# A change to a kernel

A Trainium2 kernel in raw Bass for eight cores. Each change is traced through the code before it is run; then its result is given, and at the end why.

## The inputs

From the reference program:

~~~python
kernel_name = 'mk_sandwich_d1_jaxref_1024_69ee8c'
def setup_inputs(seed: int = 0):
    np.random.seed(seed)
    _w = jnp.asarray
    def _L0_attn_setup():
        import jax, jax.numpy as jnp
        import numpy as np
        B, S, D = (1, 4096, 1024)
        H, W = (16, 512)
        HD = D // H
        key = jax.random.key(seed)
        k1, k2, k3 = jax.random.split(key, 3)
        x = jax.random.normal(k1, (B, S, D), dtype=jnp.float32)
        w_qkv = jax.random.normal(k2, (D, 3 * D), dtype=jnp.float32) * 0.02
        w_out = jax.random.normal(k3, (D, D), dtype=jnp.float32) * 0.02
        return {'x': x, 'w_qkv': w_qkv, 'w_out': w_out}
    _L0_attn_in = _L0_attn_setup()
    def _L0_ffn_setup():
        import jax, jax.numpy as jnp
        import numpy as np
        B, S, D = (1, 2048, 1024)
        I = 2048
        E = 8
        K = 2
        LIMIT = 7.0
        ALPHA = 1.702
        EPS = 1e-05
        def _swiglu(h):
            x_glu = jnp.minimum(h[..., ::2], LIMIT)
            x_lin = jnp.clip(h[..., 1::2], -LIMIT, LIMIT)
            return x_glu * jax.nn.sigmoid(ALPHA * x_glu) * (x_lin + 1.0)
        def _moe(t, gate_w, gate_b, mlp1_w, mlp1_b, mlp2_w, mlp2_b):
            T = t.shape[0]
            logits = t @ gate_w + gate_b
            top_v, top_i = jax.lax.top_k(logits, K)
            probs = jax.nn.softmax(top_v, axis=-1)
            w = jnp.zeros((T, E), t.dtype).at[jnp.arange(T)[:, None], top_i].set(probs)
            def body(acc, ew):
                w1, b1, w2, b2, we = ew
                h = _swiglu(t @ w1 + b1)
                y = h @ w2 + b2
                return (acc + we[:, None] * y, None)
            acc0 = jnp.zeros((T, t.shape[1]), t.dtype)
            acc, _ = jax.lax.scan(body, acc0, (mlp1_w, mlp1_b, mlp2_w, mlp2_b, w.T))
            return acc
        key = jax.random.key(seed)
        ks = jax.random.split(key, 4)
        s = 0.02
        return {'x': jax.random.normal(ks[0], (B, S, D), jnp.float32), 'norm_scale': jnp.ones((D,), jnp.float32), 'gate_w': jax.random.normal(ks[1], (D, E), jnp.float32) * s, 'gate_b': jnp.zeros((E,), jnp.float32), 'mlp1_w': jax.random.normal(ks[2], (E, D, 2 * I), jnp.float32) * s, 'mlp1_b': jnp.zeros((E, 2 * I), jnp.float32), 'mlp2_w': jax.random.normal(ks[3], (E, I, D), jnp.float32) * s, 'mlp2_b': jnp.zeros((E, D), jnp.float32)}
    _L0_ffn_in = _L0_ffn_setup()
    _d = {
        "L0_attn_x": _L0_attn_in["x"],
        "L0_attn_w_qkv": _L0_attn_in["w_qkv"],
        "L0_attn_w_out": _L0_attn_in["w_out"],
        "L0_ffn_norm_scale": _L0_ffn_in["norm_scale"],
        "L0_ffn_gate_w": _L0_ffn_in["gate_w"],
        "L0_ffn_gate_b": _L0_ffn_in["gate_b"],
        "L0_ffn_mlp1_w": _L0_ffn_in["mlp1_w"],
        "L0_ffn_mlp1_b": _L0_ffn_in["mlp1_b"],
        "L0_ffn_mlp2_w": _L0_ffn_in["mlp2_w"],
        "L0_ffn_mlp2_b": _L0_ffn_in["mlp2_b"],
    }
    _x0 = _d["L0_attn_x"]
    _d["L0_attn_x"] = jax.random.normal(jax.random.fold_in(jax.random.key(seed), 1), (8, 2048, 1024), dtype=_x0.dtype)
    del _x0
    return _d
~~~

## The kernel

This version passes the check below. Parts that the changes do not touch are left out, as marked.

~~~python
import numpy as np
import concourse.bass as bass
import concourse.mybir as mybir
from concourse.bass_utils import run_bass_kernel_spmd
from concourse.alu_op_type import AluOpType as OP
from contextlib import ExitStack
F32 = mybir.dt.float32
BF16 = mybir.dt.bfloat16
I32 = mybir.dt.int32
AF = mybir.ActivationFunctionType
AX = mybir.AxisListType
S, D, H, HD, W = 2048, 1024, 16, 64, 512
C = S // W
NT = S // 128
KC = D // 128
E, IH = 8, 2048
HC = IH // 128
NP = 8
WR = KC * 512 + 2 * D
B = 256
NB = 23
assert NB == E + (2 * S - 1) // B
SKIP = 1 << 20
SB_END = 229344
QE = 4
QT = 24
QB = [2, 1, 2, 1, 1, 1]
assert QT + sum(QB) == QE * E
EPS, ALPHA, LIMIT, NEG = 1e-5, 1.702, 7.0, -1.0e30
CSAT = float(ALPHA * LIMIT / (1.0 + np.exp(-ALPHA * LIMIT)))
def units(g):
    return 16 if g >= KC else 8
KCUM = [0]
for _g in range(C * KC):
    KCUM.append(KCUM[-1] + units(_g))
def key_tile(g, n):
    nk = units(g) // 2
    return n // nk, n % nk + 8 - nk
EVICT = {"qp": "qevict", "kp": "kevict", "v": "vevict", "o": "oevict"}
def schedule():
    out = []
    def add(t, *what):
        out.append((t, len(out), what))
    def group(t0, t1, kind, *args):
        for r in range(KC):
            add(t0 + (t1 - t0) * (r + 0.5) / KC, kind, *args, r)
        add(t1, EVICT[kind], *args)
    def norm(t, c, j):
        add(t, "xl", c, j)
        add(t + 1.3, "lnstat", c, j)
        add(t + 1.38, "lnrstd", c, j)
        add(t + 1.5, "lnapply", c, j)
    def residual(t, c, j):
        add(t - 1.3, "xr", c, j)
        add(t + 0.02, "ostat", c, j)
        add(t + 0.08, "orstd", c, j)
        add(t + 0.14, "oadd", c, j)
        add(t + 0.17, "rstat", c, j)
        add(t + 0.20, "rrstd", c, j)
        add(t + 0.22, "rq", c, j)
        add(t + 0.30, "rt2", c, j)
        add(t + 0.55, "t2s", c, j)
        add(t + 0.50, "x1s", c, j)
    def router(t, h, c, j):
        add(t, "qt", h, c, j)
        add(t + 0.06, "qe", h, c, j)
    def gate(t, c, j):
        add(t, "gt", c, j)
        add(t + 0.05, "gl", c, j)
    def ranks(t, c):
        add(t, "rank", c)
        add(t + 0.06, "rke", c)
    for j in range(4):
        t = -20 + j
        add(-30 + 0.1 * j if j < 2 else t - 1.7, "xl", 0, j)
# ... lines 76 to 101 left out
        def out_tile(s):
            if KC <= s < C * KC and 3 <= s % KC < 7:
                return s // KC - 1, s % KC - 3
# ... lines 105 to 142 left out
            residual(g + 1.0, *out_tile(g))
        if c >= 2 and p == 0:
            add(g + 0.4, "top2", c - 2)
    t = C * KC
    add(t, "w0", 0)
    for j in range(4):
        ts = t + 2.3 + j
# ... lines 150 to 160 left out
ORDER = schedule()
def build_nc():
    nc = bass.Bass("TRN2", target_bir_lowering=False, detect_race_conditions=False)
    x_d = nc.dram_tensor("x", [S, D], F32, kind="ExternalInput")
    wqkv_d = nc.dram_tensor("wqkv", [D, 3 * D], F32, kind="ExternalInput")
    wout_d = nc.dram_tensor("wout", [D, D], F32, kind="ExternalInput")
    ns_d = nc.dram_tensor("ns", [1, D], F32, kind="ExternalInput")
    gw_d = nc.dram_tensor("gatew", [128, KC * E], F32, kind="ExternalInput")
    gb_d = nc.dram_tensor("gateb", [128, E], F32, kind="ExternalInput")
    wpk_d = nc.dram_tensor("wpk", [E * NP * 128, WR], F32, kind="ExternalInput")
    b1_d = nc.dram_tensor("b1", [E * 128, 2 * HC], F32, kind="ExternalInput")
    b2_d = nc.dram_tensor("b2", [E, D], F32, kind="ExternalInput")
    y_d = nc.dram_tensor("y", [S, D], F32, kind="ExternalOutput")
    wbf_d = nc.dram_tensor("wbf", [E * NP * 128, WR], BF16)
    t2_d = nc.dram_tensor("t2d", [S, D], BF16)
    ids_d = nc.dram_tensor("ids", [E * S, 16], I32)
    ys_d = nc.dram_tensor("ys", [NB * B, D], F32)
    x1_d = nc.dram_tensor("x1", [S, D], F32)
    es = ExitStack()
    def sb(n, sh, dt):
        return es.enter_context(nc.sbuf_tensor(n, sh, dt))
    def sem(n):
        return es.enter_context(nc.semaphore(n))
    def at(n, sh, dt, off):
        return nc.alloc_sbuf_tensor_at(n, sh, dt, offset=off)
# ... lines 186 to 197 left out
    cle = sb("cle", [128, E * E], F32)
    cblk = sb("cblk", [128, NB], F32)
    cpj = sb("cpj", [128, NP], F32)
    tid = sb("tid", [128, NT + 15], I32)
    icol = sb("icol", [128, 1], F32)
    lst = sb("lst", [128, 16], F32)
    ost = sb("ost", [128, 16], F32)
# ... lines 205 to 214 left out
    mx, mx2, kx = sb("mx", [128, 4], F32), sb("mx2", [128, 4], F32), sb("kx", [128, 4], F32)
    pf = sb("pf", [128, 8], F32)
    cnt = sb("cnt", [128, E], F32)
    oh1, oh2, rk = sb("oh1", [128, NT * E], F32), sb("oh2", [128, NT * E], F32), sb("rk", [128, NT * E], F32)
    p1, p2 = sb("p1", [128, NT], F32), sb("p2", [128, NT], F32)
    xrr, xmr = sb("xrr", [128, NT], F32), sb("xmr", [128, NT], F32)
    posx, posi = sb("posx", [128, 2 * NT], I32), sb("posi", [128, 2 * NT], I32)
    widx = sb("widx", [128, NB * NP], I32)
    xidx = sb("xidx", [128, NB], I32)
    b1i, b2i = sb("b1i", [128, NB], I32), sb("b2i", [128, NB], I32)
    mark = sb("mark", [128, 8], F32)
    NQ, NA, NO, NKB = 4, 4, 14, 12
    za = nc.lookup_mloc(mark.name).addr + 32
    zb = za + NP * 2 * WR
# ... lines 229 to 235 left out
    kaug = at("kaug", [128, NKB * 2 * W], BF16, zb)
# ... lines 237 to 244 left out
    xre = at("xre", [128, 2 * D], F32, zb + 90112)
    t2 = at("t2", [128, 2 * D], BF16, zb + 98304)
    idt = at("idt", [128, NB * 32], I32, zb + 102400)
    assert zb + 102400 + NB * 128 <= SB_END
    wsl = [at(f"wsl{j}", [128, WR], BF16, za + j * 2 * WR) for j in range(NP)]
    xtm = [at(f"xtm{i}", [128, 2 * D], BF16, zb + i * 4096) for i in range(2)]
    xfm = [at(f"xfm{i}", [128, KC * B], BF16, zb + 8192 + i * 4096) for i in range(2)]
# ... lines 252 to 254 left out
    ysb = [at(f"ysb{i}", [128, 2 * D], F32, zb + 32768 + i * 8192) for i in range(2)]
# ... lines 256 to 258 left out
    sm = {}
    for n, w in (("nk8", E * E), ("nkm", E * E), ("nbk", E), ("incl", E), ("bas", E), ("tot", 1), ("bm", NB),
                 ("bc8", NB * E), ("ebf", NB), ("oeb", NB * E), ("obb", NB * E), ("bb", NB), ("ib", NB),
                 ("kk", NB), ("skp", NB), ("sb", NB), ("wr", NB), ("wif", NB * NP), ("b2f", NB), ("b1f", NB), ("dd", NT), ("va", NT),
                 ("pp", NT * E), ("pq", NT * E), ("pg", 2 * NT)):
        sm[n] = at(n, [128, w], F32, r)
        r += -(-4 * w // 32) * 32
    assert r <= zb + 49152
    NX, NG = 11, 6
    x1b = [at(f"x1b{i}", [128, D], F32, zb + 57344 + i * 4096 if i < NX else za + (i - NX) * 4096) for i in range(NT)]
    f = za + (NT - NX) * 4096
    gy = [[at(f"gy{i}_{s}", [128, D], F32, f + (2 * i + s) * 4096) for s in range(2)] for i in range(NG)]
    f += NG * 8192
    xin = [at(f"xin{i}", [128, D], F32, f + i * 4096) for i in range(2)]
    assert f + 8192 <= zb
    fst, fmv = at("fst", [128, NT * 12], F32, zb + 24576), at("fmv", [128, NT * 2], F32, zb + 25344)
    frr, fmr = at("frr", [128, NT], F32, zb + 25472), at("fmr", [128, NT], F32, zb + 25536)
    psS = es.enter_context(nc.psum_tensor("psS", [128, 1024], F32))
    psT = [es.enter_context(nc.psum_tensor(f"psT{i}", [128, 512], F32)) for i in range(2)]
    psO = [es.enter_context(nc.psum_tensor(f"psO{i}", [128, 512], F32)) for i in range(2)]
    psP = [es.enter_context(nc.psum_tensor(f"psP{i}", [128, 512], F32)) for i in range(2)]
# ... lines 280 to 284 left out
    wv_in, wqk_in, wo_in = [sem("wv0_in"), sem("wv1_in")], [sem("wqk0_in"), sem("wqk1_in")], sem("wo_in")
    iota_ok, const_ok = sem("iota_ok"), sem("const_ok")
    idz_st, x1_st, wbf_st = sem("idz_st"), [sem("x10_st"), sem("x11_st")], [sem(f"wbf{i}_st") for i in range(E)]
    t2_st, id_st, id_in = [sem("t20_st"), sem("t21_st")], sem("id_st"), [sem("id0_in"), sem("id1_in")]
    lnvar, lninv, t1_ok, t1T_mm, t1f_ok = sem("lnvar"), sem("lninv"), sem("t1_ok"), sem("t1T_mm"), sem("t1f_ok")
    v_mm, v_ok, qp_mm, qp_ok, kp_mm, kp_ok = sem("v_mm"), sem("v_ok"), sem("qp_mm"), sem("qp_ok"), sem("kp_mm"), sem("kp_ok")
    sc_mm, mx_ok, hl_ok, hlT_mm, hlc_ok = sem("sc_mm"), sem("mx_ok"), sem("hl_ok"), sem("hlT_mm"), sem("hlc_ok")
    shr_in = [sem("shr0_in"), sem("shr1_in")]
    k_mm, p_ok, av_mm, rc_ok, ao_ok = sem("k_mm"), sem("p_ok"), sem("av_mm"), sem("rc_ok"), sem("ao_ok")
    o_mm, oe_ok, ovar, oinv, x1_ok = sem("o_mm"), sem("oe_ok"), sem("ovar"), sem("oinv"), sem("x1_ok")
    xv_ok, rs_ok, rq_ok, t2_ok, qt_mm = sem("xv_ok"), sem("rs_ok"), sem("rq_ok"), sem("t2_ok"), sem("qt_mm")
    qe_ok, gt_mm, gl_ok, mb_ok, rk_mm, rke_ok, px_ok = [sem("qe0_ok"), sem("qe1_ok")], sem("gt_mm"), sem("gl_ok"), sem("mb_ok"), sem("rk_mm"), sem("rke_ok"), sem("px_ok")
    xid_ok, idx_ok, dd_ok, de_ok, va_ok, xr_ok, pos_ok = sem("xid_ok"), sem("idx_ok"), sem("dd_ok"), sem("de_ok"), sem("va_ok"), sem("xr_ok"), sem("pos_ok")
    b1_in, b2_in, b1a_ok = sem("b1_in"), sem("b2_in"), sem("b1a_ok")
    wf_in, w_in = [sem("wf0_in"), sem("wf1_in")], [sem(f"w{j}_in") for j in range(NP)]
    xtm_in = [sem("xtm0_in"), sem("xtm1_in")]
    xT_mm, xfa_ok, xfb_ok = sem("xT_mm"), sem("xfa_ok"), sem("xfb_ok")
    glu_mm, lin_mm, su_ok, h_ok, y2_mm, yev_ok, y_st = sem("glu_mm"), sem("lin_mm"), sem("su_ok"), sem("h_ok"), sem("y2_mm"), sem("yev_ok"), [sem("y0_st"), sem("y1_st")]
    x1_in, gy_in = [sem(f"x1{i}_in") for i in range(2)], [sem(f"gy{i}_in") for i in range(NG)]
    xin_ok, z_ok, zv_ok, zn_ok, out_ok, out_st = sem("xin_ok"), sem("z_ok"), sem("zv_ok"), sem("zn_ok"), sem("out_ok"), sem("out_st")
    def b8(t, n):
        return t.unsqueeze(2).broadcast_to([128, n, E])
    def v8(t):
        return t.rearrange("p (t e) -> p t e", e=E)
    def out_bank(c, j, h):
        if c < C - 1:
            return psP[1][:, :]
        return psS[:, h * 512:(h + 1) * 512] if j % 2 == 0 else psT[h][:, :]
    def sp_main(e):
        for what, *a in ORDER:
# ... lines 315 to 344 left out
                e.wait_ge(x1_ok, tt + 1)
                e.dma_start(out=x1_d[tt * 128:(tt + 1) * 128, :],
                            in_=xre[:, (j % 2) * D:(j % 2 + 1) * D]).then_inc(x1_st[j % 2], 16)
            elif what == "t2s":
                c, j = a
                tt = 4 * c + j
                e.wait_ge(t2_ok, tt + 1)
                e.dma_start(out=t2_d[tt * 128:(tt + 1) * 128, :], in_=t2[:, (j % 2) * D:(j % 2 + 1) * D]).then_inc(t2_st[j % 2], 16)
            elif what == "w0":
                if a[0] == 0:
# ... lines 355 to 361 left out
                for j in (range(6) if a[0] == 0 else range(6, NP)):
                    e.dma_start(out=wsl[j][:, :], in_=wbf_d[j * 128:(j + 1) * 128, :]).then_inc(wf_in[a[0]], 16)
        e.wait_ge(xid_ok, 1)
        for i in range(2):
            e.wait_ge(t2_st[i], 8 * NT)
            e.wait_ge(x1_st[i], 8 * NT)
        for tt in range(NX):
            e.dma_start(out=x1b[tt][:, :], in_=x1_d[tt * 128:(tt + 1) * 128, :]).then_inc(x1_in[0], 16)
        for b in range(NB):
            e.wait_ge(yev_ok, 4 * b + 4)
            e.dma_start(out=ys_d[b * B:(b + 1) * B, :].rearrange("(p i) d -> p (i d)", i=2), in_=ysb[b % 2][:, :]).then_inc(y_st[b % 2], 16)
        e.wait_ge(y2_mm, NB * NP)
        for tt in range(NX, NT):
            e.dma_start(out=x1b[tt][:, :], in_=x1_d[tt * 128:(tt + 1) * 128, :]).then_inc(x1_in[1], 16)
        for tt in range(NT):
            e.wait_ge(out_ok, tt + 1)
            e.dma_start(out=y_d[tt * 128:(tt + 1) * 128, :], in_=x1b[tt][:, :]).then_inc(out_st, 16)
        e.wait_ge(out_st, 16 * NT)
    def sp_params(e):
# ... lines 381 to 387 left out
    def pool_main(e):
# ... lines 389 to 398 left out
        e.iota(ceid[:, :], [[1, E]], channel_multiplier=0,
               allow_small_or_imprecise_dtypes=True).then_inc(iota_ok, 1)
        e.iota(cle[:, :], [[1, E], [-1, E]], channel_multiplier=0,
               allow_small_or_imprecise_dtypes=True).then_inc(iota_ok, 1)
        e.iota(cblk[:, :], [[1, NB]], channel_multiplier=0,
               allow_small_or_imprecise_dtypes=True).then_inc(iota_ok, 1)
        e.iota(cpj[:, :], [[128, NP]], channel_multiplier=1,
               allow_small_or_imprecise_dtypes=True).then_inc(iota_ok, 1)
        e.iota(tid[:, :], [[128, NT + 15]], channel_multiplier=1).then_inc(iota_ok, 1)
        wsrc = wqkv_d[:, :].rearrange("(k p) m -> p k m", p=128)
        wdst = wqk[:, :].rearrange("p (k m) -> p k m", k=KC)
        vdst = wvb[:, :].rearrange("p (k m) -> p k m", k=KC)
# ... lines 411 to 428 left out
    def pool_cast(e, q):
        n = NP * 128 // QE
        e.dma_start(out=wbf_d[q * n:(q + 1) * n, :], in_=wpk_d[q * n:(q + 1) * n, :],
                    max_dma_last_dim=8192).then_inc(wbf_st[q // QE], 16)
    def pool_scatter(e, c):
        if c == 0:
            e.wait_ge(idz_st, 32)
            e.wait_ge(iota_ok, 10)
        e.wait_ge(px_ok, c + 1)
        for j in range(4):
            for s in range(2):
                e.indirect_dma_start(
                    out=ids_d[:, :], out_offset=bass.IndirectOffsetOnAxis(ap=posx[:, c * 8 + s * 4 + j:c * 8 + s * 4 + j + 1], axis=0),
                    in_=tid[:, 4 * c + j:4 * c + j + 16], in_offset=None).then_inc(id_st, 16)
    def pool_ids(e, b):
        e.indirect_dma_start(
            out=idt[:, b * 32:(b + 1) * 32], out_offset=None, in_=ids_d[:, :].rearrange("(r s) w -> r (s w)", s=2),
            in_offset=bass.IndirectOffsetOnAxis(ap=xidx[:, b:b + 1], axis=0)).then_inc(id_in[b % 2], 16)
    def pool_x(e, b):
        e.wait_ge(id_in[b % 2], 16 * (b // 2 + 1))
        if b >= 2:
            e.wait_ge(xT_mm, b - 1)
        for i in range(2):
            e.indirect_dma_start(
                out=xtm[b % 2][:, i * D:(i + 1) * D], out_offset=None, in_=t2_d[:, :],
                in_offset=bass.IndirectOffsetOnAxis(ap=idt[:, b * 32 + 16 * i:b * 32 + 16 * i + 1], axis=0)).then_inc(xtm_in[b % 2], 16)
    def pool_moe(e):
        w_last, b2_last = e.to_reg(E * NP * 128 - 1), e.to_reg(E - 1)
        e.wait_ge(id_st, 128 * C)
        e.wait_ge(xid_ok, 1)
        pool_ids(e, 0)
        pool_ids(e, 1)
        for i in range(2):
            e.wait_ge(t2_st[i], 8 * NT)
        pool_x(e, 0)
        e.wait_ge(idx_ok, 1)
        for b in range(NB):
            if b >= 1:
                e.wait_ge(b1_in, 16 * b)
            e.indirect_dma_start(
                out=b1all[:, b * 2 * HC:(b + 1) * 2 * HC], out_offset=None, in_=b1_d[:, :],
                in_offset=bass.IndirectOffsetOnAxis(ap=b1i[:, b:b + 1], axis=0)).then_inc(b1_in, 16)
            if b + 2 < NB:
                pool_ids(e, b + 2)
            if b + 1 < NB:
                pool_x(e, b + 1)
            if 1 <= b < E:
                e.wait_ge(wbf_st[b], 64)
            for j in range(NP if b >= 1 else 0):
                e.wait_ge(y2_mm, (b - 1) * NP + j + 1)
                e.indirect_dma_start(
                    out=wsl[j][:, :], out_offset=None, in_=wbf_d[0:min(b + 1, E) * NP * 128, :],
                    in_offset=bass.IndirectOffsetOnAxis(ap=widx[:, b * NP + j:b * NP + j + 1], axis=0),
                    bounds_check=w_last, oob_is_err=False).then_inc(w_in[j], 16)
            for q in range(QT + sum(QB[:b]), QT + sum(QB[:b + 1])):
                pool_cast(e, q)
            if b >= 1:
                e.wait_ge(yev_ok, 4 * b)
            e.indirect_dma_start(
                out=b2bc[:, :], out_offset=None, in_=b2_d[:, :],
                in_offset=bass.IndirectOffsetOnAxis(ap=b2i[:, b:b + 1], axis=0),
                bounds_check=b2_last, oob_is_err=False).then_inc(b2_in, 16)
        e.wait_ge(pos_ok, 1)
        e.wait_ge(y_st[0], 16 * ((NB + 1) // 2))
        e.wait_ge(y_st[1], 16 * (NB // 2))
        for tt in range(NT):
            if tt >= NG:
                e.wait_ge(out_ok, tt - NG + 1)
            for s in range(2):
                e.indirect_dma_start(
                    out=gy[tt % NG][s][:, :], out_offset=None, in_=ys_d[:, :],
                    in_offset=bass.IndirectOffsetOnAxis(ap=posi[:, s * NT + tt:s * NT + tt + 1], axis=0)).then_inc(gy_in[tt % NG], 16)
    def dve_main(e):
        e.wait_ge(iota_ok, 10)
        e.tensor_scalar(mqb[:, :], irow[:, :], icol[:, :], NEG, OP.is_gt, OP.mult)
        e.tensor_scalar(mkb[:, :], irow[:, :], icol[:, :], NEG, OP.is_lt, OP.mult)
        e.tensor_scalar(idf[:, :], irow[:, :], icol[:, :], None, OP.is_equal)
        e.tensor_scalar(ust[:, :], irow[:, :], icol[:, :], None, OP.is_gt)
        e.memset(onesb[:, :], 1.0)
        e.memset(cthr[:, 0:1], -1.0)
        e.memset(cnt[:, :], 0.0)
        e.tensor_scalar(cle[:, :], cle[:, :], 0.0, None, OP.is_ge)
        e.memset(qaug[64:128, :], 0.0)
# ... lines 512 to 644 left out
    def dve_top2(e, c):
# ... lines 646 to 660 left out
        e.drain()
        e.tensor_reduce(mx2[:, :], l3, AX.X, OP.max)
        e.drain()
        e.tensor_tensor(p1[:, 4 * c:4 * c + 4], mx2[:, :], mx[:, :], OP.subtract)
        e.tensor_tensor(k3, l3, b8(mx2[:, :], 4), OP.is_ge)
        e.drain()
        e.tensor_tensor(k3, k3, desc, OP.mult)
# ... lines 668 to 673 left out
    def dve_positions(e, c):
# ... lines 675 to 683 left out
        e.drain()
        e.tensor_reduce(pf[:, 0:4], v8(ky[:, :]), AX.X, OP.add)
        e.tensor_reduce(pf[:, 4:8], v8(lg[:, :]), AX.X, OP.add)
        e.drain()
        e.tensor_copy(posx[:, 8 * c:8 * c + 8], pf[:, :]).then_inc(px_ok, 1)
    def dve_tables(e):
        s = {n: t[:, :] for n, t in sm.items()}
        def over(t, n):
            return t.unsqueeze(1).broadcast_to([128, n, E])
        e.drain()
        e.tensor_tensor(v8(s["nk8"]), b8(cnt[:, :], E), over(cthr[:, :], E), OP.is_gt)
        e.drain()
        e.tensor_reduce(s["nbk"], v8(s["nk8"]), AX.X, OP.add)
        e.drain()
        e.tensor_tensor(v8(s["nkm"]), v8(cle[:, :]), over(s["nbk"], E), OP.mult)
        e.drain()
        e.tensor_reduce(s["incl"], v8(s["nkm"]), AX.X, OP.add)
        e.drain()
        e.tensor_tensor(s["bas"], s["incl"], s["nbk"], OP.subtract)
        e.tensor_scalar(s["tot"], s["incl"][:, E - 1:E], -1.0, None, OP.add)
        e.drain()
        e.tensor_scalar(s["bm"], cblk[:, :], s["tot"], None, OP.min)
        e.drain()
        e.tensor_tensor(v8(s["bc8"]), b8(s["bm"], NB), over(s["incl"], NB), OP.is_ge)
        e.drain()
        e.tensor_reduce(s["ebf"], v8(s["bc8"]), AX.X, OP.add)
        e.drain()
        e.tensor_tensor(v8(s["oeb"]), b8(s["ebf"], NB), over(ceid[:, :], NB), OP.is_equal)
        e.drain()
        e.tensor_tensor(v8(s["obb"]), v8(s["oeb"]), over(s["bas"], NB), OP.mult)
        e.drain()
        e.tensor_reduce(s["bb"], v8(s["obb"]), AX.X, OP.add)
        e.drain()
        e.tensor_tensor(s["kk"], cblk[:, :], s["bb"], OP.subtract)
        e.tensor_scalar(s["ib"], s["ebf"], float(S // 2), icol[:, :], OP.mult, OP.add)
        e.drain()
        e.scalar_tensor_tensor(s["kk"], s["kk"], float(B // 2), s["ib"], OP.mult, OP.add)
        e.drain()
        e.tensor_copy(xidx[:, :], s["kk"]).then_inc(xid_ok, 1)
        e.memset(s["skp"][:, 0:1], 0.0)
        e.tensor_tensor(s["skp"][:, 1:NB], s["ebf"][:, 1:NB], s["ebf"][:, 0:NB - 1], OP.is_equal)
        e.drain()
        e.scalar_tensor_tensor(s["b2f"], s["skp"], float(SKIP), s["ebf"], OP.mult, OP.add)
        e.tensor_scalar(s["b1f"], s["ebf"], 128.0, icol[:, :], OP.mult, OP.add)
        e.tensor_scalar(s["sb"], s["skp"], float(SKIP), None, OP.mult)
        e.drain()
        e.tensor_copy(b2i[:, :], s["b2f"])
        e.tensor_copy(b1i[:, :], s["b1f"])
        e.scalar_tensor_tensor(s["wr"], s["ebf"], float(NP * 128), s["sb"], OP.mult, OP.add)
        e.drain()
        pieces = cpj[:, :].unsqueeze(1).broadcast_to([128, NB, NP])
        e.tensor_tensor(v8(s["wif"]), b8(s["wr"], NB), pieces, OP.add)
        e.drain()
        e.tensor_copy(widx[:, :], s["wif"]).then_inc(idx_ok, 1)
    def dve_late(e):
        s = {n: t[:, :] for n, t in sm.items()}
        mean, var = [xmv[:, :].rearrange("p (t s) -> p t s", s=2)[:, :, i] for i in range(2)]
        e.tensor_copy(s["dd"], p1[:, :]).then_inc(dd_ok, 1)
        e.tensor_scalar(s["va"], var, EPS, None, OP.add).then_inc(va_ok, 1)
        e.scalar_tensor_tensor(v8(s["pp"]), s["bas"].unsqueeze(1).broadcast_to([128, NT, E]), float(B),
                               v8(rk[:, :]), OP.mult, OP.add)
        e.drain()
        e.tensor_tensor(s["pq"], oh1[:, :], s["pp"], OP.mult)
        e.tensor_tensor(s["pp"], oh2[:, :], s["pp"], OP.mult)
        e.drain()
        e.tensor_reduce(s["pg"][:, 0:NT], v8(s["pq"]), AX.X, OP.add)
        e.tensor_reduce(s["pg"][:, NT:2 * NT], v8(s["pp"]), AX.X, OP.add)
        e.drain()
        e.tensor_copy(posi[:, :], s["pg"]).then_inc(pos_ok, 1)
        e.wait_ge(de_ok, 1)
        e.tensor_scalar(s["dd"], s["dd"], 1.0, None, OP.add)
        e.drain()
        e.reciprocal(p1[:, :], s["dd"])
        e.drain()
        e.tensor_scalar(p2[:, :], p1[:, :], -1.0, 1.0, OP.mult, OP.add)
        e.wait_ge(xr_ok, 1)
        e.scalar_tensor_tensor(xmr[:, :], mean, -1.0, xrr[:, :], OP.mult, OP.mult)
        e.drain()
    def dve_xfm(e, b, step):
        e.wait_ge(xT_mm, b + 1)
        dst = xfm[b % 2][:, :].rearrange("p (k t) -> p k t", t=B)
        e.tensor_copy(dst[:, :, 0:128], psG[step % 2][:, :].bitcast(BF16).rearrange("p (k t) -> p k t", t=128)).then_inc(xfa_ok, 1)
    def dve_moe(e):
        dve_xfm(e, 0, 0)
        for b in range(NB):
            e.wait_ge(b1_in, 16 * (b + 1))
            bg = b1all[:, b * 2 * HC:b * 2 * HC + HC]
            e.tensor_scalar(bg, bg, ALPHA, None, OP.mult).then_inc(b1a_ok, 1)
            for j in range(NP):
                n = b * NP + j
                sl = step_slot(b, pair_step(j))
                u, l = su[n % 2], tl[n % 2]
                e.wait_ge(lin_mm, n + 1)
                for hc in range(2):
                    c = b * 2 * HC + HC + 2 * j + hc
# ... lines 779 to 791 left out
        dve_y(e, NB - 1)
        for tt in range(NT):
            dve_z(e, tt)
            if tt >= 1:
                dve_out(e, tt - 1)
        dve_out(e, NT - 1)
    def dve_y(e, b):
        e.wait_ge(y2_mm, (b + 1) * NP)
        e.wait_ge(b2_in, 16 * (b + 1))
        if b >= 2:
            e.wait_ge(y_st[b % 2], 16 * (b // 2))
        for i in range(2):
            for t in range(2):
                e.scalar_tensor_tensor(ysb[b % 2][:, i * D + t * 512:i * D + (t + 1) * 512], psY[i * 2 + t],
                                       1.0 / ALPHA, b2bc[:, t * 512:(t + 1) * 512], OP.mult, OP.add).then_inc(yev_ok, 1)
    def dve_z(e, tt):
        g = gy[tt % NG]
        e.wait_ge(gy_in[tt % NG], 32 * (tt // NG + 1))
        e.wait_ge(xin_ok, tt + 1)
        e.scalar_tensor_tensor(xin[tt % 2][:, :], g[0][:, :], p1[:, tt:tt + 1], xin[tt % 2][:, :], OP.mult, OP.add)
        e.drain()
        e.scalar_tensor_tensor(g[0][:, :], g[1][:, :], p2[:, tt:tt + 1], xin[tt % 2][:, :], OP.mult, OP.add).then_inc(z_ok, 1)
        e.drain()
        e.bn_stats(fst[:, 12 * tt:12 * tt + 6], g[0][:, 0:512])
        e.bn_stats(fst[:, 12 * tt + 6:12 * tt + 12], g[0][:, 512:1024])
        e.drain()
        e.bn_aggr(fmv[:, 2 * tt:2 * tt + 2], fst[:, 12 * tt:12 * tt + 12])
        e.drain()
        e.tensor_scalar(fmr[:, tt:tt + 1], fmv[:, 2 * tt:2 * tt + 1], -1.0, None, OP.mult)
        e.tensor_scalar(frr[:, tt:tt + 1], fmv[:, 2 * tt + 1:2 * tt + 2], EPS, None, OP.add).then_inc(zv_ok, 1)
    def dve_out(e, tt):
        e.wait_ge(zn_ok, tt + 1)
        e.drain()
        e.tensor_tensor(x1b[tt][:, :], x1b[tt][:, :], gy[tt % NG][0][:, :], OP.add).then_inc(out_ok, 1)
    def act_main(e):
        for what, *a in ORDER:
            if what == "lnrstd":
# ... lines 829 to 846 left out
            elif what == "rt2":
# ... lines 848 to 850 left out
                if tt >= 2:
                    e.wait_ge(t2_st[j % 2], 16 * (tt // 2))
                e.drain()
                e.activation(t2[:, (j % 2) * D:(j % 2 + 1) * D], tmpa[j % 2][:, :], AF.Copy, scale=xss[:, tt:tt + 1]).then_inc(t2_ok, 1)
            elif what == "qe" and a[0] == 1:
                tt = 4 * a[1] + a[2]
                e.wait_ge(qt_mm, 2 * tt + 2)
                if tt >= 1:
# ... lines 859 to 907 left out
    def act_xfm(e, b, step):
        e.wait_ge(xT_mm, b + 1)
        dst = xfm[b % 2][:, :].rearrange("p (k t) -> p k t", t=B)
        e.copy(dst[:, :, 128:256], psL[step % 2][:, :].bitcast(BF16).rearrange("p (k t) -> p k t", t=128)).then_inc(xfb_ok, 1)
    def act_moe(e):
        act_xfm(e, 0, 0)
        for b in range(NB):
            for j in range(NP):
# ... lines 916 to 922 left out
                for hc in range(2):
                    c = b * 2 * HC + 2 * j + hc
                    a = e.activation(su[n % 2][:, hc * B:(hc + 1) * B], psG[sl][:, hc * B:(hc + 1) * B], AF.Silu,
                                     bias=b1all[:, c:c + 1], scale=ALPHA)
                a.then_inc(su_ok, 1)
                if b == 0 and j == 1:
                    dd, va = sm["dd"][:, :], sm["va"][:, :]
                    e.wait_ge(dd_ok, 1)
                    e.activation(dd, dd, AF.Exp).then_inc(de_ok, 1)
                    e.wait_ge(va_ok, 1)
                    e.activation(va, va, AF.Ln)
                    e.drain()
                    e.activation(xrr[:, :], va, AF.Exp, scale=-0.5).then_inc(xr_ok, 1)
                if j == 5 and b + 1 < NB:
                    act_xfm(e, b + 1, 1 + b * 9 + 6)
        for tt in range(NT):
            act_xin(e, tt)
            if tt >= 1:
                act_norm(e, tt - 1)
        act_norm(e, NT - 1)
    def act_xin(e, tt):
        if tt < NX:
            e.wait_ge(x1_in[0], 16 * NX)
        else:
            e.wait_ge(x1_in[1], 16 * (NT - NX))
        if tt >= 2:
            e.wait_ge(z_ok, tt - 1)
        else:
            e.wait_ge(y2_mm, NB * NP)
        e.activation(xin[tt % 2][:, :], x1b[tt][:, :], AF.Identity, scale=xrr[:, tt:tt + 1],
                     bias=xmr[:, tt:tt + 1]).then_inc(xin_ok, 1)
    def act_norm(e, tt):
        z = gy[tt % NG][0][:, :]
        e.wait_ge(zv_ok, tt + 1)
        e.activation(frr[:, tt:tt + 1], frr[:, tt:tt + 1], AF.Ln)
        e.drain()
        e.activation(frr[:, tt:tt + 1], frr[:, tt:tt + 1], AF.Exp, scale=-0.5)
        e.drain()
        e.activation(fmr[:, tt:tt + 1], fmr[:, tt:tt + 1], AF.Copy, scale=frr[:, tt:tt + 1])
        e.drain()
        e.activation(z, z, AF.Identity, scale=frr[:, tt:tt + 1], bias=fmr[:, tt:tt + 1]).then_inc(zn_ok, 1)
# ... lines 964 to 1109 left out
    def step_slot(b, k):
        return (1 + b * 9 + k) % 2
    def pair_step(j):
        return j if j < 6 else j + 1
# ... lines 1114 to 1179 left out
_CACHE = {}
def _host_layout(L0_attn_x, L0_attn_w_qkv, L0_attn_w_out, L0_ffn_norm_scale,
# ... lines 1182 to 1188 left out
    def up(cols):
        return cols.reshape(E, KC, 128, NP, 256).transpose(0, 3, 2, 1, 4).reshape(E, NP, 128, KC * 256)
    def bias(cols):
        return cols.reshape(E, HC, 128).transpose(0, 2, 1)
    down = w2.reshape(E, NP, 2, 128, D).transpose(0, 1, 3, 2, 4).reshape(E, NP, 128, 2 * D)
    wpk = np.concatenate([up(w1[:, :, 0::2]), up(w1[:, :, 1::2]), down], axis=3).reshape(E * NP * 128, WR)
    shared = {
# ... lines 1196 to 1200 left out
        "gateb": f(np.tile(np.asarray(L0_ffn_gate_b, np.float32)[None, :], (128, 1))),
# ... lines 1202 to 1215 left out
~~~

## The check

Each version is built for the chip and then run in the instruction-level simulator with its race detector on. The run must end, and the outputs must be finite and agree with the reference within bounds. A version can fail by a data race, a semaphore race, a deadlock, NaN or inf, wrong values, a read of memory that it has not written, or a refusal by the build. The simulator fills memory that was never written with NaN and refuses most reads of bytes that still belong to an earlier tile.

## Change 1, to the kernel above

~~~diff
--- before.py
+++ after.py
@@ -69,6 +69,7 @@
         add(t + 0.05, "gl", c, j)
     def ranks(t, c):
         add(t, "rank", c)
+        add(t + 0.01, "pexp", c)
         add(t + 0.06, "rke", c)
     for j in range(4):
         t = -20 + j
@@ -143,6 +144,7 @@
             residual(g + 1.0, *out_tile(g))
         if c >= 2 and p == 0:
             add(g + 0.4, "top2", c - 2)
+    add(10, "zero")
     t = C * KC
     add(t, "w0", 0)
     for j in range(4):
@@ -174,7 +176,7 @@
     wbf_d = nc.dram_tensor("wbf", [E * NP * 128, WR], BF16)
     t2_d = nc.dram_tensor("t2d", [S, D], BF16)
     ids_d = nc.dram_tensor("ids", [E * S, 16], I32)
-    ys_d = nc.dram_tensor("ys", [NB * B, D], F32)
+    acc_d = nc.dram_tensor("acc", [S, D], F32)
     x1_d = nc.dram_tensor("x1", [S, D], F32)
     es = ExitStack()
     def sb(n, sh, dt):
@@ -198,7 +200,7 @@
     cle = sb("cle", [128, E * E], F32)
     cblk = sb("cblk", [128, NB], F32)
     cpj = sb("cpj", [128, NP], F32)
-    tid = sb("tid", [128, NT + 15], I32)
+    tid = sb("tid", [128, NT], I32)
     icol = sb("icol", [128, 1], F32)
     lst = sb("lst", [128, 16], F32)
     ost = sb("ost", [128, 16], F32)
@@ -216,9 +218,10 @@
     pf = sb("pf", [128, 8], F32)
     cnt = sb("cnt", [128, E], F32)
     oh1, oh2, rk = sb("oh1", [128, NT * E], F32), sb("oh2", [128, NT * E], F32), sb("rk", [128, NT * E], F32)
-    p1, p2 = sb("p1", [128, NT], F32), sb("p2", [128, NT], F32)
+    pd, pp1 = sb("pd", [128, 4], F32), sb("pp1", [128, 4], F32)
+    sx, sxf = sb("sx", [128, 2 * NB], I32), sb("sxf", [128, 4], F32)
     xrr, xmr = sb("xrr", [128, NT], F32), sb("xmr", [128, NT], F32)
-    posx, posi = sb("posx", [128, 2 * NT], I32), sb("posi", [128, 2 * NT], I32)
+    posx = sb("posx", [128, 2 * NT], I32)
     widx = sb("widx", [128, NB * NP], I32)
     xidx = sb("xidx", [128, NB], I32)
     b1i, b2i = sb("b1i", [128, NB], I32), sb("b2i", [128, NB], I32)
@@ -245,7 +248,9 @@
     xre = at("xre", [128, 2 * D], F32, zb + 90112)
     t2 = at("t2", [128, 2 * D], BF16, zb + 98304)
     idt = at("idt", [128, NB * 32], I32, zb + 102400)
-    assert zb + 102400 + NB * 128 <= SB_END
+    ent = at("ent", [128, 2 * 8 * 16], I32, zb + 102400 + NB * 128)
+    entf, idtf = ent[:, :].bitcast(F32), idt[:, :].bitcast(F32)
+    assert zb + 102400 + NB * 128 + 1024 <= SB_END
     wsl = [at(f"wsl{j}", [128, WR], BF16, za + j * 2 * WR) for j in range(NP)]
     xtm = [at(f"xtm{i}", [128, 2 * D], BF16, zb + i * 4096) for i in range(2)]
     xfm = [at(f"xfm{i}", [128, KC * B], BF16, zb + 8192 + i * 4096) for i in range(2)]
@@ -259,16 +264,15 @@
     sm = {}
     for n, w in (("nk8", E * E), ("nkm", E * E), ("nbk", E), ("incl", E), ("bas", E), ("tot", 1), ("bm", NB),
                  ("bc8", NB * E), ("ebf", NB), ("oeb", NB * E), ("obb", NB * E), ("bb", NB), ("ib", NB),
-                 ("kk", NB), ("skp", NB), ("sb", NB), ("wr", NB), ("wif", NB * NP), ("b2f", NB), ("b1f", NB), ("dd", NT), ("va", NT),
-                 ("pp", NT * E), ("pq", NT * E), ("pg", 2 * NT)):
+                 ("kk", NB), ("skp", NB), ("sb", NB), ("wr", NB), ("wif", NB * NP), ("b2f", NB), ("b1f", NB), ("va", NT)):
         sm[n] = at(n, [128, w], F32, r)
         r += -(-4 * w // 32) * 32
     assert r <= zb + 49152
-    NX, NG = 11, 6
+    NX = 11
     x1b = [at(f"x1b{i}", [128, D], F32, zb + 57344 + i * 4096 if i < NX else za + (i - NX) * 4096) for i in range(NT)]
     f = za + (NT - NX) * 4096
-    gy = [[at(f"gy{i}_{s}", [128, D], F32, f + (2 * i + s) * 4096) for s in range(2)] for i in range(NG)]
-    f += NG * 8192
+    zt = [at(f"zt{i}", [128, D], F32, f + i * 4096) for i in range(NT)]
+    f += NT * 4096
     xin = [at(f"xin{i}", [128, D], F32, f + i * 4096) for i in range(2)]
     assert f + 8192 <= zb
     fst, fmv = at("fst", [128, NT * 12], F32, zb + 24576), at("fmv", [128, NT * 2], F32, zb + 25344)
@@ -294,13 +298,14 @@
     o_mm, oe_ok, ovar, oinv, x1_ok = sem("o_mm"), sem("oe_ok"), sem("ovar"), sem("oinv"), sem("x1_ok")
     xv_ok, rs_ok, rq_ok, t2_ok, qt_mm = sem("xv_ok"), sem("rs_ok"), sem("rq_ok"), sem("t2_ok"), sem("qt_mm")
     qe_ok, gt_mm, gl_ok, mb_ok, rk_mm, rke_ok, px_ok = [sem("qe0_ok"), sem("qe1_ok")], sem("gt_mm"), sem("gl_ok"), sem("mb_ok"), sem("rk_mm"), sem("rke_ok"), sem("px_ok")
-    xid_ok, idx_ok, dd_ok, de_ok, va_ok, xr_ok, pos_ok = sem("xid_ok"), sem("idx_ok"), sem("dd_ok"), sem("de_ok"), sem("va_ok"), sem("xr_ok"), sem("pos_ok")
+    xid_ok, idx_ok, va_ok, xr_ok, pe_ok = sem("xid_ok"), sem("idx_ok"), sem("va_ok"), sem("xr_ok"), sem("pe_ok")
+    sx_ok, ys_ok, acz_st, acc_st = sem("sx_ok"), sem("ys_ok"), sem("acz_st"), [sem("acc0_st"), sem("acc1_st")]
     b1_in, b2_in, b1a_ok = sem("b1_in"), sem("b2_in"), sem("b1a_ok")
     wf_in, w_in = [sem("wf0_in"), sem("wf1_in")], [sem(f"w{j}_in") for j in range(NP)]
     xtm_in = [sem("xtm0_in"), sem("xtm1_in")]
     xT_mm, xfa_ok, xfb_ok = sem("xT_mm"), sem("xfa_ok"), sem("xfb_ok")
-    glu_mm, lin_mm, su_ok, h_ok, y2_mm, yev_ok, y_st = sem("glu_mm"), sem("lin_mm"), sem("su_ok"), sem("h_ok"), sem("y2_mm"), sem("yev_ok"), [sem("y0_st"), sem("y1_st")]
-    x1_in, gy_in = [sem(f"x1{i}_in") for i in range(2)], [sem(f"gy{i}_in") for i in range(NG)]
+    glu_mm, lin_mm, su_ok, h_ok, y2_mm, yev_ok = sem("glu_mm"), sem("lin_mm"), sem("su_ok"), sem("h_ok"), sem("y2_mm"), sem("yev_ok")
+    x1_in, zt_in = [sem(f"x1{i}_in") for i in range(2)], [sem(f"zt{i}_in") for i in range(NT)]
     xin_ok, z_ok, zv_ok, zn_ok, out_ok, out_st = sem("xin_ok"), sem("z_ok"), sem("zv_ok"), sem("zn_ok"), sem("out_ok"), sem("out_st")
     def b8(t, n):
         return t.unsqueeze(2).broadcast_to([128, n, E])
@@ -345,6 +350,10 @@
                 e.wait_ge(x1_ok, tt + 1)
                 e.dma_start(out=x1_d[tt * 128:(tt + 1) * 128, :],
                             in_=xre[:, (j % 2) * D:(j % 2 + 1) * D]).then_inc(x1_st[j % 2], 16)
+            elif what == "zero":
+                for tt in range(NT):
+                    e.dma_start(out=acc_d[tt * 128:(tt + 1) * 128, :].rearrange("(p r) d -> p (r d)", p=32),
+                                in_=kaug[96:128, 0:8 * D].bitcast(F32)).then_inc(acz_st, 16)
             elif what == "t2s":
                 c, j = a
                 tt = 4 * c + j
@@ -367,12 +376,13 @@
             e.wait_ge(x1_st[i], 8 * NT)
         for tt in range(NX):
             e.dma_start(out=x1b[tt][:, :], in_=x1_d[tt * 128:(tt + 1) * 128, :]).then_inc(x1_in[0], 16)
-        for b in range(NB):
-            e.wait_ge(yev_ok, 4 * b + 4)
-            e.dma_start(out=ys_d[b * B:(b + 1) * B, :].rearrange("(p i) d -> p (i d)", i=2), in_=ysb[b % 2][:, :]).then_inc(y_st[b % 2], 16)
         e.wait_ge(y2_mm, NB * NP)
         for tt in range(NX, NT):
             e.dma_start(out=x1b[tt][:, :], in_=x1_d[tt * 128:(tt + 1) * 128, :]).then_inc(x1_in[1], 16)
+        for i in range(2):
+            e.wait_ge(acc_st[i], 32 * ((NB + 1 - i) // 2))
+        for tt in range(NT):
+            e.dma_start(out=zt[tt][:, :], in_=acc_d[tt * 128:(tt + 1) * 128, :]).then_inc(zt_in[tt], 16)
         for tt in range(NT):
             e.wait_ge(out_ok, tt + 1)
             e.dma_start(out=y_d[tt * 128:(tt + 1) * 128, :], in_=x1b[tt][:, :]).then_inc(out_st, 16)
@@ -404,7 +414,7 @@
                allow_small_or_imprecise_dtypes=True).then_inc(iota_ok, 1)
         e.iota(cpj[:, :], [[128, NP]], channel_multiplier=1,
                allow_small_or_imprecise_dtypes=True).then_inc(iota_ok, 1)
-        e.iota(tid[:, :], [[128, NT + 15]], channel_multiplier=1).then_inc(iota_ok, 1)
+        e.iota(tid[:, :], [[128, NT]], channel_multiplier=1).then_inc(iota_ok, 1)
         wsrc = wqkv_d[:, :].rearrange("(k p) m -> p k m", p=128)
         wdst = wqk[:, :].rearrange("p (k m) -> p k m", k=KC)
         vdst = wvb[:, :].rearrange("p (k m) -> p k m", k=KC)
@@ -433,17 +443,28 @@
     def pool_scatter(e, c):
         if c == 0:
             e.wait_ge(idz_st, 32)
-            e.wait_ge(iota_ok, 10)
         e.wait_ge(px_ok, c + 1)
         for j in range(4):
             for s in range(2):
                 e.indirect_dma_start(
                     out=ids_d[:, :], out_offset=bass.IndirectOffsetOnAxis(ap=posx[:, c * 8 + s * 4 + j:c * 8 + s * 4 + j + 1], axis=0),
-                    in_=tid[:, 4 * c + j:4 * c + j + 16], in_offset=None).then_inc(id_st, 16)
+                    in_=ent[:, (c % 2 * 8 + s * 4 + j) * 16:(c % 2 * 8 + s * 4 + j + 1) * 16], in_offset=None).then_inc(id_st, 16)
     def pool_ids(e, b):
         e.indirect_dma_start(
             out=idt[:, b * 32:(b + 1) * 32], out_offset=None, in_=ids_d[:, :].rearrange("(r s) w -> r (s w)", s=2),
             in_offset=bass.IndirectOffsetOnAxis(ap=xidx[:, b:b + 1], axis=0)).then_inc(id_in[b % 2], 16)
+    def pool_acc(e, b, s_last):
+        e.wait_ge(ys_ok, 2 * b + 2)
+        e.wait_ge(sx_ok, b + 1)
+        if b >= 1:
+            e.wait_ge(acc_st[1 - b % 2], 32 * ((b + 1) // 2))
+        else:
+            e.wait_ge(acz_st, 16 * NT)
+        for i in range(2):
+            e.indirect_dma_start(
+                out=acc_d[:, :], out_offset=bass.IndirectOffsetOnAxis(ap=sx[:, 2 * b + i:2 * b + i + 1], axis=0),
+                in_=ysb[b % 2][:, i * D:(i + 1) * D], in_offset=None, bounds_check=s_last, oob_is_err=False,
+                compute_op=OP.add).then_inc(acc_st[b % 2], 16)
     def pool_x(e, b):
         e.wait_ge(id_in[b % 2], 16 * (b // 2 + 1))
         if b >= 2:
@@ -453,7 +474,7 @@
                 out=xtm[b % 2][:, i * D:(i + 1) * D], out_offset=None, in_=t2_d[:, :],
                 in_offset=bass.IndirectOffsetOnAxis(ap=idt[:, b * 32 + 16 * i:b * 32 + 16 * i + 1], axis=0)).then_inc(xtm_in[b % 2], 16)
     def pool_moe(e):
-        w_last, b2_last = e.to_reg(E * NP * 128 - 1), e.to_reg(E - 1)
+        w_last, b2_last, s_last = e.to_reg(E * NP * 128 - 1), e.to_reg(E - 1), e.to_reg(S - 1)
         e.wait_ge(id_st, 128 * C)
         e.wait_ge(xid_ok, 1)
         pool_ids(e, 0)
@@ -480,6 +501,8 @@
                     out=wsl[j][:, :], out_offset=None, in_=wbf_d[0:min(b + 1, E) * NP * 128, :],
                     in_offset=bass.IndirectOffsetOnAxis(ap=widx[:, b * NP + j:b * NP + j + 1], axis=0),
                     bounds_check=w_last, oob_is_err=False).then_inc(w_in[j], 16)
+                if j == 2 and b >= 2:
+                    pool_acc(e, b - 2, s_last)
             for q in range(QT + sum(QB[:b]), QT + sum(QB[:b + 1])):
                 pool_cast(e, q)
             if b >= 1:
@@ -488,16 +511,11 @@
                 out=b2bc[:, :], out_offset=None, in_=b2_d[:, :],
                 in_offset=bass.IndirectOffsetOnAxis(ap=b2i[:, b:b + 1], axis=0),
                 bounds_check=b2_last, oob_is_err=False).then_inc(b2_in, 16)
-        e.wait_ge(pos_ok, 1)
-        e.wait_ge(y_st[0], 16 * ((NB + 1) // 2))
-        e.wait_ge(y_st[1], 16 * (NB // 2))
+        pool_acc(e, NB - 2, s_last)
+        pool_acc(e, NB - 1, s_last)
         for tt in range(NT):
-            if tt >= NG:
-                e.wait_ge(out_ok, tt - NG + 1)
-            for s in range(2):
-                e.indirect_dma_start(
-                    out=gy[tt % NG][s][:, :], out_offset=None, in_=ys_d[:, :],
-                    in_offset=bass.IndirectOffsetOnAxis(ap=posi[:, s * NT + tt:s * NT + tt + 1], axis=0)).then_inc(gy_in[tt % NG], 16)
+            e.wait_ge(zn_ok, tt + 1)
+            e.tensor_tensor(x1b[tt][:, :], x1b[tt][:, :], zt[tt][:, :], OP.add).then_inc(out_ok, 1)
     def dve_main(e):
         e.wait_ge(iota_ok, 10)
         e.tensor_scalar(mqb[:, :], irow[:, :], icol[:, :], NEG, OP.is_gt, OP.mult)
@@ -661,7 +679,9 @@
         e.drain()
         e.tensor_reduce(mx2[:, :], l3, AX.X, OP.max)
         e.drain()
-        e.tensor_tensor(p1[:, 4 * c:4 * c + 4], mx2[:, :], mx[:, :], OP.subtract)
+        if c >= 1:
+            e.wait_ge(pe_ok, c)
+        e.tensor_tensor(pd[:, :], mx2[:, :], mx[:, :], OP.subtract)
         e.tensor_tensor(k3, l3, b8(mx2[:, :], 4), OP.is_ge)
         e.drain()
         e.tensor_tensor(k3, k3, desc, OP.mult)
@@ -685,6 +705,21 @@
         e.tensor_reduce(pf[:, 0:4], v8(ky[:, :]), AX.X, OP.add)
         e.tensor_reduce(pf[:, 4:8], v8(lg[:, :]), AX.X, OP.add)
         e.drain()
+        ce = [ent[:, c % 2 * 128 + s * 64:c % 2 * 128 + (s + 1) * 64].rearrange("p (j w) -> p j w", w=16) for s in range(2)]
+        cf = [entf[:, c % 2 * 128 + s * 64:c % 2 * 128 + (s + 1) * 64].rearrange("p (j w) -> p j w", w=16) for s in range(2)]
+        e.wait_ge(pe_ok, c + 1)
+        if c >= 2:
+            e.wait_ge(id_st, 128 * (c - 1))
+        e.tensor_scalar(pp1[:, :], pd[:, :], 1.0, None, OP.add)
+        for s in range(2):
+            e.tensor_copy(ce[s][:, :, 0], tid[:, 4 * c:4 * c + 4])
+            e.tensor_copy(cf[s][:, :, 2], tid[:, 4 * c:4 * c + 4])
+        e.drain()
+        e.reciprocal(pp1[:, :], pp1[:, :])
+        e.drain()
+        e.tensor_copy(cf[0][:, :, 1], pp1[:, :])
+        e.tensor_tensor(cf[1][:, :, 1], pd[:, :], pp1[:, :], OP.mult)
+        e.drain()
         e.tensor_copy(posx[:, 8 * c:8 * c + 8], pf[:, :]).then_inc(px_ok, 1)
     def dve_tables(e):
         s = {n: t[:, :] for n, t in sm.items()}
@@ -736,29 +771,17 @@
         e.drain()
         e.tensor_copy(widx[:, :], s["wif"]).then_inc(idx_ok, 1)
     def dve_late(e):
-        s = {n: t[:, :] for n, t in sm.items()}
         mean, var = [xmv[:, :].rearrange("p (t s) -> p t s", s=2)[:, :, i] for i in range(2)]
-        e.tensor_copy(s["dd"], p1[:, :]).then_inc(dd_ok, 1)
-        e.tensor_scalar(s["va"], var, EPS, None, OP.add).then_inc(va_ok, 1)
-        e.scalar_tensor_tensor(v8(s["pp"]), s["bas"].unsqueeze(1).broadcast_to([128, NT, E]), float(B),
-                               v8(rk[:, :]), OP.mult, OP.add)
-        e.drain()
-        e.tensor_tensor(s["pq"], oh1[:, :], s["pp"], OP.mult)
-        e.tensor_tensor(s["pp"], oh2[:, :], s["pp"], OP.mult)
-        e.drain()
-        e.tensor_reduce(s["pg"][:, 0:NT], v8(s["pq"]), AX.X, OP.add)
-        e.tensor_reduce(s["pg"][:, NT:2 * NT], v8(s["pp"]), AX.X, OP.add)
-        e.drain()
-        e.tensor_copy(posi[:, :], s["pg"]).then_inc(pos_ok, 1)
-        e.wait_ge(de_ok, 1)
-        e.tensor_scalar(s["dd"], s["dd"], 1.0, None, OP.add)
-        e.drain()
-        e.reciprocal(p1[:, :], s["dd"])
-        e.drain()
-        e.tensor_scalar(p2[:, :], p1[:, :], -1.0, 1.0, OP.mult, OP.add)
+        e.tensor_scalar(sm["va"][:, :], var, EPS, None, OP.add).then_inc(va_ok, 1)
         e.wait_ge(xr_ok, 1)
-        e.scalar_tensor_tensor(xmr[:, :], mean, -1.0, xrr[:, :], OP.mult, OP.mult)
-        e.drain()
+        e.scalar_tensor_tensor(xmr[:, :], mean, -1.0, xrr[:, :], OP.mult, OP.mult).then_inc(va_ok, 1)
+    def dve_sx(e, b):
+        e.wait_ge(id_in[b % 2], 16 * (b // 2 + 1))
+        cols = idtf[:, b * 32:(b + 1) * 32].rearrange("p (i w) -> p i w", w=16)
+        f = sxf[:, b % 2 * 2:b % 2 * 2 + 2]
+        e.tensor_scalar(f, cols[:, :, 1], 0.0, float(SKIP), OP.is_equal, OP.mult)
+        e.drain()
+        e.tensor_tensor(sx[:, 2 * b:2 * b + 2], f, cols[:, :, 2], OP.add).then_inc(sx_ok, 1)
     def dve_xfm(e, b, step):
         e.wait_ge(xT_mm, b + 1)
         dst = xfm[b % 2][:, :].rearrange("p (k t) -> p k t", t=B)
@@ -769,6 +792,7 @@
             e.wait_ge(b1_in, 16 * (b + 1))
             bg = b1all[:, b * 2 * HC:b * 2 * HC + HC]
             e.tensor_scalar(bg, bg, ALPHA, None, OP.mult).then_inc(b1a_ok, 1)
+            dve_sx(e, b)
             for j in range(NP):
                 n = b * NP + j
                 sl = step_slot(b, pair_step(j))
@@ -792,37 +816,28 @@
         dve_y(e, NB - 1)
         for tt in range(NT):
             dve_z(e, tt)
-            if tt >= 1:
-                dve_out(e, tt - 1)
-        dve_out(e, NT - 1)
     def dve_y(e, b):
         e.wait_ge(y2_mm, (b + 1) * NP)
         e.wait_ge(b2_in, 16 * (b + 1))
         if b >= 2:
-            e.wait_ge(y_st[b % 2], 16 * (b // 2))
+            e.wait_ge(acc_st[b % 2], 32 * (b // 2))
         for i in range(2):
             for t in range(2):
                 e.scalar_tensor_tensor(ysb[b % 2][:, i * D + t * 512:i * D + (t + 1) * 512], psY[i * 2 + t],
                                        1.0 / ALPHA, b2bc[:, t * 512:(t + 1) * 512], OP.mult, OP.add).then_inc(yev_ok, 1)
     def dve_z(e, tt):
-        g = gy[tt % NG]
-        e.wait_ge(gy_in[tt % NG], 32 * (tt // NG + 1))
+        z = zt[tt][:, :]
+        e.wait_ge(zt_in[tt], 16)
         e.wait_ge(xin_ok, tt + 1)
-        e.scalar_tensor_tensor(xin[tt % 2][:, :], g[0][:, :], p1[:, tt:tt + 1], xin[tt % 2][:, :], OP.mult, OP.add)
-        e.drain()
-        e.scalar_tensor_tensor(g[0][:, :], g[1][:, :], p2[:, tt:tt + 1], xin[tt % 2][:, :], OP.mult, OP.add).then_inc(z_ok, 1)
-        e.drain()
-        e.bn_stats(fst[:, 12 * tt:12 * tt + 6], g[0][:, 0:512])
-        e.bn_stats(fst[:, 12 * tt + 6:12 * tt + 12], g[0][:, 512:1024])
+        e.tensor_tensor(z, z, xin[tt % 2][:, :], OP.add).then_inc(z_ok, 1)
+        e.drain()
+        e.bn_stats(fst[:, 12 * tt:12 * tt + 6], z[:, 0:512])
+        e.bn_stats(fst[:, 12 * tt + 6:12 * tt + 12], z[:, 512:1024])
         e.drain()
         e.bn_aggr(fmv[:, 2 * tt:2 * tt + 2], fst[:, 12 * tt:12 * tt + 12])
         e.drain()
         e.tensor_scalar(fmr[:, tt:tt + 1], fmv[:, 2 * tt:2 * tt + 1], -1.0, None, OP.mult)
         e.tensor_scalar(frr[:, tt:tt + 1], fmv[:, 2 * tt + 1:2 * tt + 2], EPS, None, OP.add).then_inc(zv_ok, 1)
-    def dve_out(e, tt):
-        e.wait_ge(zn_ok, tt + 1)
-        e.drain()
-        e.tensor_tensor(x1b[tt][:, :], x1b[tt][:, :], gy[tt % NG][0][:, :], OP.add).then_inc(out_ok, 1)
     def act_main(e):
         for what, *a in ORDER:
             if what == "lnrstd":
@@ -852,6 +867,10 @@
                     e.wait_ge(t2_st[j % 2], 16 * (tt // 2))
                 e.drain()
                 e.activation(t2[:, (j % 2) * D:(j % 2 + 1) * D], tmpa[j % 2][:, :], AF.Copy, scale=xss[:, tt:tt + 1]).then_inc(t2_ok, 1)
+            elif what == "pexp":
+                c = a[0]
+                e.wait_ge(mb_ok, c + 1)
+                e.activation(pd[:, :], pd[:, :], AF.Exp).then_inc(pe_ok, 1)
             elif what == "qe" and a[0] == 1:
                 tt = 4 * a[1] + a[2]
                 e.wait_ge(qt_mm, 2 * tt + 2)
@@ -926,20 +945,28 @@
                                      bias=b1all[:, c:c + 1], scale=ALPHA)
                 a.then_inc(su_ok, 1)
                 if b == 0 and j == 1:
-                    dd, va = sm["dd"][:, :], sm["va"][:, :]
-                    e.wait_ge(dd_ok, 1)
-                    e.activation(dd, dd, AF.Exp).then_inc(de_ok, 1)
+                    va = sm["va"][:, :]
                     e.wait_ge(va_ok, 1)
                     e.activation(va, va, AF.Ln)
                     e.drain()
                     e.activation(xrr[:, :], va, AF.Exp, scale=-0.5).then_inc(xr_ok, 1)
+                if j == 1 and b >= 1:
+                    act_y(e, b - 1)
                 if j == 5 and b + 1 < NB:
                     act_xfm(e, b + 1, 1 + b * 9 + 6)
+        act_y(e, NB - 1)
+        e.wait_ge(va_ok, 2)
         for tt in range(NT):
             act_xin(e, tt)
             if tt >= 1:
                 act_norm(e, tt - 1)
         act_norm(e, NT - 1)
+    def act_y(e, b):
+        e.wait_ge(id_in[b % 2], 16 * (b // 2 + 1))
+        e.wait_ge(yev_ok, 4 * b + 4)
+        for i in range(2):
+            y = ysb[b % 2][:, i * D:(i + 1) * D]
+            e.activation(y, y, AF.Copy, scale=idtf[:, b * 32 + i * 16 + 1:b * 32 + i * 16 + 2]).then_inc(ys_ok, 1)
     def act_xin(e, tt):
         if tt < NX:
             e.wait_ge(x1_in[0], 16 * NX)
@@ -952,7 +979,7 @@
         e.activation(xin[tt % 2][:, :], x1b[tt][:, :], AF.Identity, scale=xrr[:, tt:tt + 1],
                      bias=xmr[:, tt:tt + 1]).then_inc(xin_ok, 1)
     def act_norm(e, tt):
-        z = gy[tt % NG][0][:, :]
+        z = zt[tt][:, :]
         e.wait_ge(zv_ok, tt + 1)
         e.activation(frr[:, tt:tt + 1], frr[:, tt:tt + 1], AF.Ln)
         e.drain()
~~~

### Trace

1. Hunks, in order.
- `ranks` adds event `pexp`; `schedule` adds `zero` at time 10.
- DRAM `ys` becomes `acc` [S, D].
- `tid` shrinks to NT columns. `p1`, `p2` and `posi` go; `pd`, `pp1`, `sx` and `sxf` come.
- `ent` [128, 256] I32 is placed behind `idt`, with F32 views `entf` and `idtf`.
- `sm` loses `dd`, `pp`, `pq`, `pg`; `gy` becomes sixteen `zt` tiles.
- Semaphores: `pe_ok`, `sx_ok`, `ys_ok`, `acz_st`, `acc_st[2]`, `zt_in[16]` come; `y_st`, `gy_in`, `dd_ok`, `de_ok`, `pos_ok` go.
- SP zeroes `acc`, drops the `ys` stores and loads `zt`.
- Pool scatters `ent` instead of `tid`, adds `pool_acc`, and does the final add.
- DVE: `pd` in `dve_top2`, an entry builder in `dve_positions`, a short `dve_late`, `dve_sx`, a new `dve_z`.
- ACT: `pexp`, `act_y`, a wait on `va_ok` for 2.

2. Left out or partly left out: `schedule`, `sp_main`, `pool_main`, `dve_main`, `dve_top2`, `dve_positions`, `dve_moe`, `act_main`, `act_moe`. Nothing below guesses at them.

3. Zeroing. The target of 128 rows becomes 32 × 4096 F32. The source `kaug[96:128, 0:8*D]` is 8192 BF16, which is 4096 F32, so the shapes match. `pool_acc(0)` waits `acz_st` for 256 = 16·16, all stores. The clearing of `kaug` rows 96–127 and SP's wait on it lie in left-out lines.

4. Space. The `ent` assert adds 1024 bytes. Small buffers, padded to 32: `tid` −64, `p1`/`p2` to `pd`/`pp1` −64, `posi` −128, `sx` +192, `sxf` +32, net −32. The total depends on unseen allocations. In the tail, 5·4096 + 16·4096 + 8192 = 94208, under 8·2·6144 = 98304. The `x1b` tiles below `NX` end at zb + 57344 + 45056 = zb + 102400, just where `idt` begins.

5. Gate values. `pd` = mx2 − mx is written before a drain in `dve_top2`. `pexp` waits `mb_ok`, exponentiates in place and increments `pe_ok`. `dve_positions(c)` waits `pe_ok` for c+1, forms 1/(1+e) and e/(1+e) with drains between the dependent operations, and drains before the `px_ok` increment. The next `dve_top2` waits `pe_ok` for c. Two sides of `pd` are ordered; that `dve_positions(c-1)` precedes `dve_top2(c)` depends on unseen schedule times.

6. What does the scatter read? Each `in_=ent[...]` takes 16 words, and the printed writes fill only columns 0, 1 and 2. No printed line writes columns 3–15. Those bytes go as I32 through `ids_d` into `idt`; `idt` users read only column 0, 1 or 2. The words are copied and never used in arithmetic. This is a real candidate for a never-written read, though a plain copy of unused integer words may pass unreported.

7. Reuse of `ent`. The slot is `c % 2`. For c=2 DVE overwrites slot 0, which chunk 0's scatters read. The guard is `e.wait_ge(id_st, 128 * (c - 1))`, so 128 for c=2 and 256 for c=3. Who increments `id_st`? Every scatter of every chunk does: 8 DMAs × 16 = 128 per chunk, all on one semaphore.
- c=0: Pool waits `px_ok` for 1 and issues eight DMAs, up to 128.
- c=1: Pool waits `px_ok` for 2 and issues eight more. `pool_scatter(1)` contains no wait on `id_st`, so chunk 0's DMAs may be in flight still.
- c=2: DVE signalled `px_ok` for 2 in `dve_positions(1)`, so sixteen DMAs may be counting when it waits for 128.

Does the Pool queue order them? The Trainium skill, on DMA, says that DMAs on one queue are not ordered in completion and that each of 16 engines posts its own +1. It gives this case directly: with two DMAs in flight on one semaphore, a threshold can pass before the earlier one has landed. Here early increments of chunk 1 can stand in for missing ones of chunk 0, and 128 does not mean that chunk 0's reads of slot 0 are finished. At c=3 the wait for 256 has the same choice between chunks 1 and 2. The old code waited only for the grand total, `128 * C`, where no substitution is possible. This is a semaphore race, with a possible overwrite of `ent` behind it.

8. `id_in[b%2]`: Pool issues `pool_ids(b+2)` only after `pool_x(b)` has waited for block b, so the new waiters in `dve_sx` and `act_y` are sound. `acc_st`: b=1 waits `acc_st[0]` for 32, b=2 waits `acc_st[1]` for 32, b=3 waits `acc_st[0]` for 64. One block's pair is therefore in flight at a time. SP's final thresholds are 32·12 and 32·11, exact totals for 23 blocks. `zt_in[tt]` has one DMA each.

9. Accumulation. The skill warns about repeated destinations in one accumulating DMA, and about overlapping accumulates. Within a block the rows belong to one expert, so tokens are distinct; entries with zero weight get SKIP and exceed `s_last`. Blocks are serialised by step 8. Accumulation is issued from Pool, as required.

10. `ysb`: `dve_y(b)` waits `acc_st[b%2]` for 32·(b//2), `act_y` waits `yev_ok` for 4b+4, and `pool_acc` waits `ys_ok` for 2b+2. At Pool's block 2, j=2, `pool_acc(0)` needs `act_y(0)`, which ACT runs in block 1 at j=1. No cycle shows; where DVE calls `dve_y` is left out.

11. Tail. `zt` overlays `wsl`; SP loads it after `y2_mm` 184. `dve_z` waits `zt_in` and `xin_ok`; the Pool add waits `zn_ok`, which follows ACT's reads of `x1b`; SP stores after `out_ok`. `xmr` is published by the second `va_ok` increment. SBUF operands only, legal on Pool.

12. Weighing. The arithmetic and the accumulation chain hold. Step 6 is met earlier in time but concerns unused integer padding. Step 7 is structural: the intermediate wait on a shared `id_st` can be met by either chunk's increments, and no printed line orders them. The forecast is a failure reported as a semaphore race at that wait, with the unwritten `ent` columns as the second candidate.

Verdict before the run: it fails with a semaphore race (chance of passing: 13 in 100).

### Result

The version read memory that it had not written, or went out of bounds.

~~~text
RuntimeError: Attempt to read data for sbuf tensor ent_65 (id: 78) accessed memory that's partially uninitialized
~~~

## Trying a fix

Step 6 found it: `ent_65` is `ent`, whose 16-word entries get only words 0 to 2, so the first scatter reads 13 unwritten words. One memset supplies them. Two waits also order step 7's `id_st` counts and the zero stores before `xtm` overwrites `kaug`.

~~~diff
--- before.py
+++ after.py
@@ -444,4 +444,6 @@
         if c == 0:
             e.wait_ge(idz_st, 32)
+        if c >= 1:
+            e.wait_ge(id_st, 128 * c)
         e.wait_ge(px_ok, c + 1)
         for j in range(4):
@@ -477,4 +479,5 @@
         w_last, b2_last, s_last = e.to_reg(E * NP * 128 - 1), e.to_reg(E - 1), e.to_reg(S - 1)
         e.wait_ge(id_st, 128 * C)
+        e.wait_ge(acz_st, 16 * NT)
         e.wait_ge(xid_ok, 1)
         pool_ids(e, 0)
@@ -526,4 +529,5 @@
         e.memset(cthr[:, 0:1], -1.0)
         e.memset(cnt[:, :], 0.0)
+        e.memset(entf[:, :], 0.0)
         e.tensor_scalar(cle[:, :], cle[:, :], 0.0, None, OP.is_ge)
         e.memset(qaug[64:128, :], 0.0)
~~~

The memset covers both slots before any entry is built. Waiting for 128 * c puts each chunk's increments after those of the chunk before, so DVE's 128 and 256 become sound. The acz_st wait for 256 precedes the first write to xtm. No wait depends on later work of its own queue. The remaining risk is the hidden ordering of the zero source and the detector's view of accumulating scatters. Chance of passing: 72 in 100.

The patched version passed the check.

The run confirms that the padding was the reported fault; the patched version was not run on a chip. The memset cures it and leaves every used word as it was. No run tested the two waits alone, so neither is proven needed. The `id_st` wait gives up overlap between chunks' scatters and holds Pool's queue; one semaphore for each `c % 2` slot of `ent` would be another way.

## Why change 1 failed

The deciding rule is the check's own: a version fails by "a read of memory that it has not written", and a copy is a read.

In the passing kernel the scatter's source was `tid`, widened to `NT + 15` columns and filled whole by `iota`, so `tid[:, 4 * c + j:4 * c + j + 16]` was always written.

On a chip the stale words would travel through `ids_d` into `idt`, where every printed use takes word 0, 1 or 2 of an entry, so this fault alone changes no result: only the checker objects.

The trace in hindsight. Step 6 held the cause and gave it away: it found columns 3–15 unwritten, then said "a plain copy of unused integer words may pass unreported". That was assumed; the check made no exception for this copy or its unused words. The old `NT + 15` width of `tid`, cut to `NT` in this change, also showed that the padding had been filled on purpose.

Step 12 noted that step 6 is met earlier, yet ranked step 7 first. Chunk 0's scatter comes before any `id_st` wait at c=2, and the read fails on every schedule.

Step 7's reasoning stands by the Trainium skill's DMA page on two DMAs sharing a semaphore, but no run showed the race: the failing version stopped at the read, and the patched version already had the extra wait. With that wait, chunk 1's increments come after the 128 that DVE counts, so they can no longer stand in for them.

Step 3 checked that `pool_acc(0)` waits for all the zero stores, but not who overwrites their source. `xtm` and `kaug` both start at `zb`, and `pool_x(0)` writes `xtm` before that wait. No run showed a race there either.

To carry over. When a DMA's source is switched to a new buffer, compare the words it sends with the words written first; a padded entry copied whole needs its padding written, even if nobody uses it.
